# A change to a kernel

A Trainium2 kernel in raw Bass. Each change is traced through the code before it is run; then its result is given, and at the end why.

## The inputs

From the reference program:

~~~python
kernel_name = 'mk_xattn_ffn_d4_seqx_r8_530e8c'
~~~

The reference program's inputs, by name, type and shape:

~~~text
x: float32 [4, 256, 256]
itok_BxS_13_99985: int32 [4, 256]
ctx_2048: float32 [4, 256, 256]
L0_ffn_w1: float32 [682, 256]
L0_ffn_w3: float32 [682, 256]
L0_ffn_w2: float32 [256, 682]
L1_xattn_w: float32 [256]
L1_xattn_u: float32 [256]
L1_ffn_gate_weight: float32 [64, 256]
L1_ffn_inv_mapping: int32 [8, 8]
L1_ffn_mask_up_W: float32 [8, 256, 8]
L1_ffn_gate_W: float32 [8, 176, 256]
L1_ffn_gate_qa: float32 [8, 8, 8, 256]
L1_ffn_gate_qb: float32 [8, 8, 176, 8]
L1_ffn_gate_scale: float32 [8, 176]
L1_ffn_up_W: float32 [8, 176, 256]
L1_ffn_up_qa: float32 [8, 8, 8, 256]
L1_ffn_up_qb: float32 [8, 8, 176, 8]
L1_ffn_up_scale: float32 [8, 176]
L1_ffn_down_W: float32 [8, 256, 176]
L1_ffn_down_qa: float32 [8, 8, 8, 176]
L1_ffn_down_qb: float32 [8, 8, 256, 8]
L1_ffn_down_scale: float32 [8, 256]
L1_ffn_sh_gate_W: float32 [352, 256]
L1_ffn_sh_up_W: float32 [352, 256]
L1_ffn_sh_down_W: float32 [256, 352]
L2_xattn_Wq: float32 [256, 256]
L2_xattn_bq: float32 [256]
L2_xattn_Wkv: float32 [256, 512]
L2_xattn_bkv: float32 [512]
L2_xattn_Wp: float32 [256, 256]
L2_xattn_bp: float32 [256]
L2_ffn_w1: float32 [704, 256]
L2_ffn_w2: float32 [704, 256]
L2_ffn_w3: float32 [256, 704]
L3_xattn_Wq: float32 [256, 256]
L3_xattn_Wg: float32 [256, 256]
L3_xattn_bg: float32 [256]
L3_xattn_Wkv: float32 [512, 256]
L3_xattn_Wo: float32 [256, 256]
L3_ffn_gate_w: float32 [1024, 256]
L3_ffn_up_w: float32 [1024, 256]
L3_ffn_down_w: float32 [256, 1024]
~~~

## The kernel

This version passes the check below. Parts that the changes do not touch are left out, as marked.

~~~python
from contextlib import ExitStack
import math
import concourse.bass as bass
from concourse import mybir
ALU = mybir.AluOpType
ACT = mybir.ActivationFunctionType
AX = mybir.AxisListType
F32 = mybir.dt.float32
BF16 = mybir.dt.bfloat16
I32 = mybir.dt.int32
I16 = mybir.dt.int16
F16 = mybir.dt.float16
F32R = mybir.dt.float32r
P = 128
D = 256
# ... lines 16 to 19 left out
TT = TOK // P
# ... lines 21 to 33 left out
HEADS = 16
HD = D // HEADS
# ... lines 36 to 44 left out
def build(nc, a, out, stop=None):
# ... lines 46 to 49 left out
    with ExitStack() as ctx:
        def sb(name, shape, dt=F32):
            return ctx.enter_context(nc.sbuf_tensor(name, shape, dt))
        def sem(name):
            return ctx.enter_context(nc.semaphore(name))
        ps = ctx.enter_context(nc.psum_tensor("ps", [P, 8, 512], F32))
# ... lines 56 to 66 left out
        ident_b = sb("ident_b", [P, P], BF16)
# ... lines 68 to 164 left out
                  q=c([BATCH, SEQ + 1]), e1=c([BATCH, SEQ]), e2=c([BATCH, SEQ]), ev=c([BATCH, SEQ]),
                  no=c([BATCH, SEQ]), e3=c([BATCH, SEQ]), e4=c([BATCH, SEQ]), num=c([BATCH, SEQ]),
                  den=c([BATCH, SEQ]))
        c = Cut(0)
        masked = Cut(0)([2, 2, TOK], F32R)
        rt = dict(mx=c([TT]), sum=c([TT]), e=c([TT, NE]), sc=c([TT, NE + 2]), top=c([TT, 8]),
                  mr=c([TT, NE + 2]), wd=c([TT, NE]), wdT=c([TOK]), fl=c([TT, NE]), fm=c([TT, NE]),
                  gmx=c([TT * NF]), gt=c([TT, GATES]))
        moe = dict(xe=xc[:, 0], s=xc[:, 1], h=sq[:, 0, :], pack=sq[:, 1, :], wr=act_buf[:, :, :], sr=hid_buf[:, :, :],
                   aw=c([HALF]), xe_parts=c([TH, 2, KC, HALF], F32R))
        part_weights(slots[0])
        assert c.at / 256 <= 45.25
        c = Cut(0)
        q3 = c([TT, HEADS, 3, HD], BF16)
        k3 = c([TT, HEADS, 3, HD], BF16)
        k_end = c.at / 256
        q_s = c([HEADS, TOK], BF16)
        k_s = c([HEADS, TOK], BF16)
        v_tok = c([TT, D], F16)
        q_tok = c([TT, D])
        k_tok = c([TT, D])
        v_t = xc[:, :, :, :].rearrange("p h k t -> p (h k t)").rearrange("p (k t) -> p k t", k=KC)
        vn_t = sq[:, :, :].rearrange("p k t -> p (k t)").bitcast(BF16).rearrange("p (k t) -> p k t", k=KC)
        att_small = dict(amax=c([TT * HEADS]), inv=c([TT * HEADS]), sq=c([TT, HEADS]), sk=c([TT * HEADS]),
                         z=c([TT, HEADS]), rz=c([HEADS]), nm=c([3]), bias=c([3]), sv=c([KC]), vinv=c([KC]),
                         vmax=c([KC]), bvp=c([KC]), bpp=c([KC]), vout=c([KC]))
        c2 = Cut(0)
        wkv2 = c2([KC, 2 * D])
        wq2 = c2([KC, D])
        bq_row = c2([D], parts=1)
        bk_row = c2([D], parts=1)
        wp2 = hid_buf[:, 1, :].rearrange("p (k n) -> p k n", k=KC)
# ... lines 197 to 203 stand in the diff
        wt_l2 = [c([KC, H2], F32R), c([KC, H2], F32R), c([6, D], F32R)]
        lx_nat = [c([KC, D]), c([KC, D]), c([KC, D]), c([4, D])]
        lx_t = [c([KC, D]), c([KC, D]), c([KC, D]), c([KC, 2 * D])]
        c3 = Cut(c.at / 256)
        xn_parts["l2"] = [c3([KC, TOK], F32R) for _ in range(2)]
        hid_parts["l2"] = c3([3, 2, HALF], F32R)
        assert c3.at / 256 <= late_at
        kf = c([TT, D])
        v1 = c([TT, KC, P + 1])
        lx_min = c([2, D])
        lx_exp = c([2, D])
        bd = c([BATCH, KC, P])
        dd = c([BATCH, KC, P])
        bg = c([KC])
        lx_qmin = c([2, KC, SEQ])
        lx_q = c([2, KC, SEQ])
        lx_gate = c([2, KC, SEQ])
        lx_den = c([KC, SEQ])
        lx_o = c([2, KC, SEQ])
        wt_l3 = [c([KC, H3]), c([KC, H3]), c([8, D])]
        assert c.at / 256 <= late_at
        c = Cut(0)
        mxq = c([8 * D])
        mx_s = c([2, 64])
        xn_tok = c([TT, D])
        xq_t = c([KC, TOK])
        h_tok = c([2, H3])
        h_act = c([H3])
        hq_t = c([2, 8, P])
        x_tok = c([TT, D])
        res = c([2, D])
        dve_step, act_step, pool_step = sem("dve_step"), sem("act_step"), sem("pool_step")
        const_ready = sem("const_ready")
        load = {n: sem("load_" + n) for n in ("ctx", "x", "tid", "l0", "l1", "mu", "wku", "inv", "moe0", "moe1",
                                               "l2w", "l2x", "l2", "l3x", "bg", "l3")}
        turned, evac_act, evac_dve = sem("turned"), sem("evac_act"), sem("evac_dve")
        weights_fixed = sem("weights_fixed")
        x_ready = sem("x_ready")
        ln_mean, ln_xc, ln_sq, ln_var, ln_sd, ln_diag, ln_rows, xn_ready = (sem(n) for n in (
            "ln_mean", "ln_xc", "ln_sq", "ln_var", "ln_sd", "ln_diag", "ln_rows", "xn_ready"))
        hid_ready, act_ready, gated, hid_used, y_ready = (sem(n) for n in (
            "hid_ready", "act_ready", "gated", "hid_used", "y_ready"))
        xn_high, xn_low, hid_high, hid_low = (sem(n) for n in ("xn_high", "xn_low", "hid_high", "hid_low"))
        tern_part, tern_sum = sem("tern_part"), sem("tern_sum")
        mx_step = sem("mx_step")
        exp_in, exp_out = sem("exp_in"), sem("exp_out")
        wk_o, wk_e2, wk_p, wk_num = (sem(n) for n in ("wk_o", "wk_e2", "wk_p", "wk_num"))
        rt_logits, rt_wd, rt_wdt, rt_wdt_sb, rt_flat, rt_gt, rt_gatest, rt_gates_sb = (sem(n) for n in (
            "rt_logits", "rt_wd", "rt_wdt", "rt_wdt_sb", "rt_flat", "rt_gt", "rt_gatest", "rt_gates_sb"))
        moe_masked, moe_fixed, moe_turn_a, moe_turn_d, moe_ev_act, moe_ev_dve, slots_clear = (sem(n) for n in (
            "moe_masked", "moe_fixed", "moe_turn_a", "moe_turn_d", "moe_ev_act", "moe_ev_dve", "slots_clear"))
        moe_xh, moe_xl, moe_high = sem("moe_xh"), sem("moe_xl"), sem("moe_high")
        (moe_mu, moe_wrm, moe_srm, moe_xe, moe_wr, moe_sr, moe_a, moe_aw, moe_h, moe_s, moe_sm, moe_hg, moe_ad,
         moe_awd, moe_y, moe_x) = (sem(n) for n in (
             "moe_mu", "moe_wrm", "moe_srm", "moe_xe", "moe_wr", "moe_sr", "moe_a", "moe_aw", "moe_h", "moe_s",
             "moe_sm", "moe_hg", "moe_ad", "moe_awd", "moe_y", "moe_x"))
# ... lines 260 to 268 stand in the diff
            "lx_kv", "lx_min_r", "lx_exp_r", "lx_kf", "lx_v", "lx_sum", "lx_bd"))
        lx_qg, lx_qmin_r, lx_act, lx_qf, lx_att, lx_or, lx_x = (sem(n) for n in (
            "lx_qg", "lx_qmin_r", "lx_act", "lx_qf", "lx_att", "lx_or", "lx_x"))
        xt_turned, xt_copied, xq_ready, xq_turned, xq_copied = (sem(n) for n in (
            "xt_turned", "xt_copied", "xq_ready", "xq_turned", "xq_copied"))
        res_copied = sem("res_copied")
        m_gu, m_act, m_mul, m_h, m_ht, m_htc, m_o, m_res = (sem(n) for n in (
            "m_gu", "m_act", "m_mul", "m_h", "m_ht", "m_htc", "m_o", "m_res"))
        stored = [sem("stored_even"), sem("stored_odd")]
        groups = []
        def turn_in(rows, nat, dst, wait, fixed):
            full = rows // P
            todo = [(r, 2) for r in range(0, full - 1, 2)]
            if full % 2:
                todo.append((full - 1, 1))
            todo = [(r * P, [P] * n) for r, n in todo]
            if rows % P:
                todo.append((full * P, [rows % P]))
            for r0, ws in todo:
                turns = [(P, w, k * 256 + j * P, nat[0:w, r0 // P + j, k * P:(k + 1) * P])
                         for k in range(KC) for j, w in enumerate(ws)]
                n = sum(ws)
                groups.append((turns, [(dst[:, :, r0:r0 + n], P, 0, 256, n)], wait, fixed))
        def turn_out(cols, nat, dst, wait, fixed):
            full = cols // P
            for c0 in range(0, full, 2):
                n = min(2, full - c0)
                turns = [(P, P, j * 256 + r * P, nat[:, r, (c0 + j) * P:(c0 + j + 1) * P])
                         for j in range(n) for r in range(KC)]
                groups.append((turns, [(dst[:, c0:c0 + n, :], P, 0, 256, 256)], wait, fixed))
            if cols % P:
                w = cols % P
# ... lines 301 to 360 left out
        def copy_out(eng, name, dve, part=None):
            for g in part_of(name, part):
                if by_dve[g] != dve:
                    continue
                eng.wait_ge(turned, g + 1)
                for dst, m, col, step, n in groups[g][1]:
# ... lines 367 to 370 left out
                    else:
                        last = eng.activation(dst, src, ACT.Copy)
                last.then_inc(evac_dve if dve else evac_act, 1)
        def std_ffn(name, wts, h):
            ch = chunks(h)
            return dict(name=name, n=len(ch), rows=[w for _, w in ch],
                        w1=lambda k, i: wts[0][:, k, ch[i][0]:ch[i][0] + ch[i][1]],
                        w3=lambda k, i: wts[1][:, k, ch[i][0]:ch[i][0] + ch[i][1]],
                        w2=lambda i, o: wts[2][0:ch[i][1], i, o * P:(o + 1) * P])
        l0x = dict(name="l0x", n=4 * KC, rows=[P] * 4 * KC,
                   w1=lambda k, i: ctx_t[:, k, i * P:(i + 1) * P], w3=None,
                   w2=lambda i, o: ctx_t[:, i % KC, (i // KC) * SEQ + o * P:(i // KC) * SEQ + (o + 1) * P])
        l0 = std_ffn("l0", wt_l0, H0)
        l1 = std_ffn("l1", wt_l1, H1)
        l2 = std_ffn("l2", wt_l2, H2)
        unit = split_unit = 0
        for s in (l0x, l0, l1, l2):
            s["u0"], s["v0"] = unit, split_unit
            unit += TH * s["n"]
            s["split"] = s["name"] in SPLIT
            if s["split"]:
                split_unit += TH * s["n"]
        LN = dict(l0x=0, l0=1, wkv=2, l1=3, l2x=4, l2=5, l3x=6, l3=7)
        def ln_bank(name, h):
            return 4 if (name, h) in (("l0x", 0), ("l1", 0), ("l1", 1), ("l2", 0)) else 6
        INSIDE = dict(l0x=(("l0x", 1), ("l0", 0)), l0=(("l0", 1), ("wkv", 0)), l1=(None, ("l2x", 0)),
                      l2=(("l2", 1), ("l3x", 0)))
        def ln_steps(n):
            if n < 6:
                return dict(mean=0, xc=0, sq=1, var=1, sd=2, diag=2, rows=2, xn=2, parts=2)
            if n == 6:
                return dict(mean=1, xc=1, sq=2, var=2, sd=3, diag=3, rows=4, xn=5, parts=5)
            return dict(mean=1, xc=1, sq=2, var=3, sd=4, diag=4, rows=5, xn=6, parts=7)
        def head_by_dve(n):
            return n >= 2 * HEADS - 14 and n % 2 == 1
# ... lines 406 to 417 stand in the diff
            sp.dma_start(x_nat, a["x"].rearrange("b (c p) d -> p (b c) d", p=P)).then_inc(load["x"], 16)
            sp.dma_start(ctx_nat, a["ctx_2048"].rearrange("b (c p) d -> p (b c) d", p=P)).then_inc(load["ctx"], 16)
            sp.dma_start(tid, a["itok_BxS_13_99985"].rearrange("b s -> (b s)").partition_broadcast(P)
                         ).then_inc(load["tid"], 16)
            def rows_in(dst, src, s):
                full = src.shape[0] // P
                sp.dma_start(dst[:, 0:full, :], src[0:full * P, :].rearrange("(c p) d -> p c d", p=P)).then_inc(s, 16)
                if src.shape[0] % P:
                    sp.dma_start(dst[0:src.shape[0] % P, full, :], src[full * P:, :]).then_inc(s, 16)
            for w, n in zip(w_l0, ("L0_ffn_w1", "L0_ffn_w3", "L0_ffn_w2")):
                rows_in(w, a[n], load["l0"])
            for w, n in zip(w_l1, ("L1_ffn_sh_gate_W", "L1_ffn_sh_up_W", "L1_ffn_sh_down_W")):
                rows_in(w, a[n], load["l1"])
            sp.dma_start(gw_nat[0:NE, :], a["L1_ffn_gate_weight"]).then_inc(load["mu"], 16)
            for k in range(KC):
                sp.dma_start(mu_nat[:, k], a["L1_ffn_mask_up_W"][:, k * P:(k + 1) * P, :].rearrange("f p k -> p f k")
                             ).then_inc(load["mu"], 16)
            sp.dma_start(inv_row[0:NE], a["L1_ffn_inv_mapping"].rearrange("f k -> (f k)").partition_broadcast(NE)
                         ).then_inc(load["inv"], 16)
            for w, n in zip(w_l2, ("L2_ffn_w1", "L2_ffn_w2", "L2_ffn_w3")):
                rows_in(w, a[n], load["l2"])
            for w, n in zip(w_l3, ("L3_ffn_gate_w", "L3_ffn_up_w", "L3_ffn_down_w")):
                rows_in(w, a[n], load["l3"])
            def load_slot(f, s):
                b = slots[s]
                done = load[f"moe{s}"]
                f1 = bass.ds(f, 1)
                def go(dst, src, columns=False):
                    sp.dma_start(dst, src, allow_slow_non_contiguous=columns).then_inc(done, 16)
                for j, (w, qb, qa, sc) in enumerate((
                        ("L1_ffn_gate_W", "L1_ffn_gate_qb", "L1_ffn_gate_qa", "L1_ffn_gate_scale"),
                        ("L1_ffn_up_W", "L1_ffn_up_qb", "L1_ffn_up_qa", "L1_ffn_up_scale"))):
# ... lines 450 to 459 left out
                down = a["L1_ffn_down_W"][f1].rearrange("f (c p) d -> p (f c) d", p=P)
                go(b["d"][:, :, PACK:], down[:, :, 0:P])
                go(b["d"][:, :, 64:PACK], down[:, :, P:INNER])
                dqa = a["L1_ffn_down_qa"][f1].rearrange("f k r d -> (f k r) d")
                go(b["dqa"][0:64, PACK:], dqa[:, 0:P])
                go(b["dqa"][0:64, 64:PACK], dqa[:, P:INNER])
                for i in range(KC):
                    go(b["d"][:, i, 0:64].rearrange("p (k r) -> p k r", k=NK),
                       a["L1_ffn_down_qb"][f1, :, i * P:(i + 1) * P, :].rearrange("f k p r -> p (f k) r"))
                go(b["s_down"], a["L1_ffn_down_scale"][f1].rearrange("f (c p) -> p (f c)", p=P), True)
            sp.wait_ge(x_ready, 2 * LN["wkv"] + 2)
            for n, d in (("L1_xattn_w", wk["w"]), ("L1_xattn_u", wk["u"])):
                sp.dma_start(d, a[n].rearrange("(k p) -> p k", p=P),
                             allow_slow_non_contiguous=True).then_inc(load["wku"], 16)
            sp.wait_ge(slots_clear, 1)
            load_slot(0, 0)
            load_slot(1, 1)
            with sp.Fori(1, NF // 2) as pair:
                for s in range(2):
                    sp.wait_ge(moe_turn_a, pair * 4 + (2 * s - 2))
                    sp.wait_ge(moe_turn_d, pair * 4 + (2 * s - 2))
                    load_slot(pair * 2 + s, s)
            sp.wait_ge(moe_x, 2 * NF + 1)
            bkv = a["L2_xattn_bkv"]
            for d, w in ((wkv2, a["L2_xattn_Wkv"]), (wq2, a["L2_xattn_Wq"])):
                sp.dma_start(d, w.rearrange("(k p) n -> p k n", p=P)).then_inc(load["l2w"], 16)
            sp.dma_start(bq_row, a["L2_xattn_bq"].unsqueeze(0)).then_inc(load["l2w"], 16)
            sp.dma_start(bk_row, bkv[0:D].unsqueeze(0)).then_inc(load["l2w"], 16)
            sp.wait_ge(x_ready, 2 * LN["l2x"] + 2)
            sp.dma_start(wp2, a["L2_xattn_Wp"].rearrange("(k p) n -> p k n", p=P)).then_inc(load["l2x"], 16)
            sp.dma_start(att_small["bvp"], bkv[D:2 * D].rearrange("(k p) -> p k", p=P),
                             allow_slow_non_contiguous=True).then_inc(load["l2x"], 16)
# ... lines 492 to 502 stand in the diff
            sp.dma_start(bg, a["L3_xattn_bg"].rearrange("(k p) -> p k", p=P),
                             allow_slow_non_contiguous=True).then_inc(load["bg"], 16)
            rows = out.rearrange("b (c p) d -> (b c) p d", p=P)
            for t in range(TT):
                sp.wait_ge(m_res, t + 1)
                sp.dma_start(rows[t], res[:, t % 2, :]).then_inc(stored[t % 2], 16)
            for s in stored:
                sp.wait_ge(s, 16 * TT // 2)
        @block.gpsimd
        def _(pool):
            made = 0
            def step(ins):
                nonlocal made
                made += 1
                ins.then_inc(pool_step, 1)
                pool.wait_ge(pool_step, made)
            step(pool.memset(ones[:, :], 1.0))
            step(pool.memset(mean_w[:, :], 1.0 / D))
            step(pool.memset(eps_col[:, :], LN_EPS))
            step(pool.affine_select(out=ident[:, :], in_=ones[:, :], compare_op=ALU.is_equal, fill=0.0, base=0,
                                    pattern=[[-1, P]], channel_multiplier=1))
            step(pool.tensor_copy(ident_b[:, :], ident[:, :]))
            pool.sem_inc(const_ready, 1)
            hm = head_mask[:, :].rearrange("p (a b) -> p a b", a=P // HD)
            on = ones[:, :].rearrange("p (a b) -> p a b", a=P // HD)
            step(pool.affine_select(out=hm, in_=on, compare_op=ALU.is_ge, fill=0.0, base=0,
                                    pattern=[[-HD, P // HD], [0, HD]], channel_multiplier=1))
            step(pool.affine_select(out=hm, in_=hm, compare_op=ALU.is_ge, fill=0.0, base=HD - 1,
                                    pattern=[[HD, P // HD], [0, HD]], channel_multiplier=-1))
            g0 = group_mask[0:NE, :]
            step(pool.memset(group_mask, 1.0))
            step(pool.affine_select(out=g0, in_=g0, compare_op=ALU.is_ge, fill=0.0, base=0,
# ... lines 535 to 571 left out
        def _(pe):
            def mm(o, l, r, start, stop):
                return pe.matmul(o, l, r, start=start, stop=stop)
            def ln_mean_of(name, h):
# ... lines 576 to 580 left out
                for k in range(KC):
                    last = mm(ps[:, ln_bank(name, h), :], mean_w[:, :], x_t[:, k, tok(h)], k == 0, k == KC - 1)
                last.then_inc(ln_mean, 1)
            def ln_var_of(name, h):
# ... lines 585 to 588 left out
                for j in range(4):
                    for k in range(KC):
                        last = mm(ps[:, ln_bank(name, h) + 1, j:j + 1], sq[:, k, j * P:(j + 1) * P], mean_w[:, 0:1],
                                  k == 0, k == KC - 1)
                last.then_inc(ln_var, 1)
            def ln_rows_of(name, h):
                pe.wait_ge(ln_diag, 2 * LN[name] + h + 1)
                mm(ps[:, ln_bank(name, h) + 1, :], ones[:, :], rsd_diag[:, :, :].rearrange("p a b -> p (a b)"), True,
                   True).then_inc(ln_rows, 1)
            def ffn(s, between=None):
# ... lines 599 to 602 left out
                for h in range(TH):
# ... lines 604 to 610 left out
                    def down(i):
# ... lines 612 to 622 left out
                        for o in range(KC):
                            for part in hid:
                                last = mm(ps[:, 4 + o, :], s["w2"](i, o), part[0:r], i == 0 and part is hid[0],
                                          i == s["n"] - 1 and part is hid[-1])
                        last.then_inc(hid_used, 1)
                    for i in range(s["n"]):
# ... lines 629 to 633 left out
                        for j, w in enumerate([s["w1"], s["w3"]] if s["w3"] else [s["w1"]]):
                            for k in range(KC):
                                for x in xs:
                                    last = mm(ps[0:r, b + j, :], w(k, i), x[:, k, tok(h)], k == 0 and x is xs[0],
# ... lines 638 to 651 left out
            def ternary(n):
# ... lines 653 to 655 left out
                mm(ps[:, 7, 0:6], ones[:, :], tern_s[n - 1][:, 0:6], True, True).then_inc(tern_sum, 1)
# ... lines 657 to 711 left out
            for t in range(TT):
                for k in range(KC):
                    last = mm(ps[:, 0, t * NE:(t + 1) * NE], xn_t[:, k, t * P:(t + 1) * P], gw_t[:, k, :],
# ... lines 715 to 726 left out
            for t in range(TT):
                last = mm(ps[:, 3, t * NE:(t + 1) * NE], rt["wdT"][0:NE, t * P:(t + 1) * P], esel[0:NE, :], True, True)
# ... lines 729 to 734 left out
            def correction(f, s, h):
# ... lines 736 to 742 left out
                mm(ps[:, 7, :], rep_r[0:GATES, :], g[0], True, False)
                mm(ps[:, 7, :], rep_r[0:GATES, :], g[1], False, True).then_inc(moe_wrm, 1)
                for o in range(KC):
                    high, low = (mu_parts[0:GATES, j, o * P:(o + 1) * P] for j in range(2))
                    mm(ps[:, o, :], high, g[0], True, False)
                    mm(ps[:, o, :], high, g[1], False, False)
                    last = mm(ps[:, o, :], low, g[0], False, True)
                last.then_inc(moe_mu, 1)
                pe.wait_ge(moe_wr, n + 1)
                mm(ps[:, 7, :], sc_rep_r[0:GATES, :], g[0], True, False)
                mm(ps[:, 7, :], sc_rep_r[0:GATES, :], g[1], False, True).then_inc(moe_srm, 1)
            def in_parts(o, w, h, start, stop):
                m = w.shape[2] // KC
                for k in range(KC):
                    for i, j in ((0, 0), (0, 1), (1, 0)):
                        last = mm(o, w[:, i, k * m:(k + 1) * m], moe["xe_parts"][:, h, j, k, :],
# ... lines 759 to 767 left out
            def inner(f, s, h, last_expert):
# ... lines 769 to 780 left out
                mm(ps[:, 2, :], b["qbT"][0:64, :], aw[0:64, :], False, True).then_inc(moe_h, 1)
                mm(ps[:, 3, :], b["qbT"][64:128, :], aw[64:128, :], False, True).then_inc(moe_h, 1)
                mm(ps[0:PACK, 4, :], b["qb_restT"], aw, False, True).then_inc(moe_h, 1)
            def down_codes(f, s, h):
                n = f * 2 + h
                pe.wait_ge(moe_hg, n * 2 + 2)
                mm(ps[0:64, 2, :], slots[s]["dqaT"], moe["h"], True, False)
                mm(ps[0:64, 2, :], slots[s]["dqa_restT"][64:PACK, :], moe["pack"][64:PACK, :], False, True
                   ).then_inc(moe_ad, 1)
            def result_first(f, s, h):
                n = f * 2 + h
                pe.wait_ge(moe_x, n + 1)
                for o in range(KC):
                    mm(ps[:, 5 + o, :], slots[s]["dT"][:, o * P:(o + 1) * P], moe["h"], True, False)
            def result_second(f, s, h):
                n = f * 2 + h
                pe.wait_ge(moe_awd, n + 1)
                for o in range(KC):
                    last = mm(ps[:, 5 + o, :], slots[s]["packT"][0:PACK, o * P:(o + 1) * P], moe["pack"][0:PACK, :],
# ... lines 800 to 827 left out
            for n in range(2 * TT):
# ... lines 829 to 839 left out
                for k in range(KC):
                    mm(o, src[:, k, t * P:(t + 1) * P], w[:, k, 0:D], k == 0, False)
                mm(o, ones[0:1, :], row, False, True).then_inc(pj_ready, 1)
            for h in range(TH):
                for o in range(KC):
                    n = 2 * h + o
                    bnk = (4, 5, 6, 7)[n]
                    for k in range(KC):
                        last = mm(ps[:, bnk, :], wkv2[:, k, D + o * P:D + (o + 1) * P], ctx_t[:, k, tok(h)],
                                  k == 0, k == KC - 1)
                    last.then_inc(v_ready, 1)
            for n in range(2 * HEADS):
                src = (k3, q3)[n // HEADS]
                if n % HEADS == 0:
                    pe.wait_ge(qk_split, 2 + 2 * (n // HEADS))
                if n >= 2:
                    pe.wait_ge(head_copied, n - 1)
                else:
                    pe.wait_ge(pj_used, 2 * TT)
                o = ps[:, n % 2, :].bitcast(BF16)
                for t in range(TT):
                    last = pe.transpose(o[0:3 * HD, t * P:(t + 1) * P],
                                        src[:, t, n % HEADS].rearrange("p a b -> p (a b)"), ident_b[:, :])
                last.then_inc(head_turned, 1)
            pe.wait_ge(vn_ready, 1)
            for k in range(KC):
                o = ps[:, 2 + k, :].bitcast(BF16)
                for t in range(TT):
                    last = pe.transpose(o[:, t * P:(t + 1) * P], vn_t[:, k, t * P:(t + 1) * P], ident_b[:, :])
                last.then_inc(vn_turned, 1)
            pe.wait_ge(head_copied, 2 * HEADS)
            pe.wait_ge(v_copied, KC)
            def scores(u):
                t, i = divmod(u, HEADS)
                if u >= 3:
                    pe.wait_ge(att_exp, u - 2)
                for kh in range(2):
# ... lines 877 to 896 stand in the diff
                for k in range(KC):
                    for j in range(4):
                        last = pe.transpose(ps[:, 2 * h + k, j * P:(j + 1) * P],
                                            o_tok[:, 4 * h + j, k * P:(k + 1) * P], ident[:, :])
                    last.then_inc(ot_turned, 1)
            for h in range(TH):
                pe.wait_ge(ot_copied, 2 * h + 2)
                for o in range(KC):
                    for k in range(KC):
                        last = mm(ps[:, 4 + 2 * h + o, :], wp2[:, k, o * P:(o + 1) * P], o_t[:, k, tok(h)],
                                  k == 0, k == KC - 1)
                last.then_inc(att_done, 1)
            pe.wait_ge(x_ready, 2 * LN["l2"] + 2)
            ln_mean_of("l2", 0)
            pe_turn(pe, "l2", (0, 2))
            ln_var_of("l2", 0)
            ln_rows_of("l2", 0)
            pe_turn(pe, "l2", (1, 2))
            evacuated(pe, marks["l2"][1])
            ffn(l2)
            pe_turn(pe, "lx")
            evacuated(pe, marks["lx"][1])
            ln_mean_of("l3x", 1)
            for t in range(TT):
                if t == TT // 2:
                    ln_var_of("l3x", 1)
                    ln_rows_of("l3x", 1)
                if t >= 2:
                    pe.wait_ge(lx_kf, t - 1)
                    pe.wait_ge(lx_v, t - 1)
                for j in range(2):
                    for k in range(KC):
                        last = mm(ps[:, 2 * j + t % 2, 0:D], ctx_t[:, k, t * P:(t + 1) * P],
# ... lines 930 to 933 left out
            for b in range(BATCH):
                for m in range(KC):
                    for j in range(2):
                        t = 2 * b + j
                        last = mm(ps[:, b, m * (P + 1):(m + 1) * (P + 1)], kf[:, t, m * P:(m + 1) * P], v1[:, t, m, :],
# ... lines 939 to 944 left out
            def query_and_gate(b):
# ... lines 946 to 948 left out
                for j in range(2):
                    for o in range(KC):
                        for k in range(KC):
                            last = mm(ps[:, j, o * SEQ:(o + 1) * SEQ], lx_t[j][:, k, o * P:(o + 1) * P],
# ... lines 953 to 955 left out
            for b in range(BATCH):
                pe.wait_ge(lx_qf, b + 1)
                for j, w in enumerate((bd, dd)):
                    for m in range(KC):
                        last = mm(ps[:, 2 + j, m * SEQ:(m + 1) * SEQ], w[:, b, m, :], lx_q[:, b % 2, m, :], True, True)
# ... lines 961 to 967 left out
                for o in range(KC):
                    for k in range(KC):
                        last = mm(ps[:, 4, o * SEQ:(o + 1) * SEQ], lx_t[2][:, k, o * P:(o + 1) * P],
# ... lines 971 to 1000 left out
            def gate_up(t):
# ... lines 1002 to 1004 left out
                for i in range(4):
                    j, c2_ = divmod(i, 2)
                    for k in range(KC):
                        last = mm(ps[:, i, :], xq_t[:, k, t * P:(t + 1) * P],
# ... lines 1009 to 1021 left out
            def down(t):
# ... lines 1023 to 1025 left out
                for k in range(8):
                    last = mm(ps[:, 6, 0:D], hq_t[:, t % 2, k, :], wt_l3[2][:, k, :], k == 0, k == 7)
# ... lines 1028 to 1040 left out
        def _(act):
# ... lines 1042 to 1052 left out
            def ln_high(name, h):
                if name in SPLIT:
                    act.wait_ge(xn_ready, 2 * LN[name] + h + 1)
                    act.activation(xn_parts[name][0][:, :, tok(h)], xn_t[:, :, tok(h)], ACT.Copy).then_inc(xn_high, 1)
            def hidden_high(s, h, i):
# ... lines 1058 to 1061 left out
                act.activation(hid_parts[s["name"]][0:r, v % 3, 0, :], hid_buf[0:r, u % 2, :], ACT.Copy
# ... lines 1063 to 1108 left out
            def copy_first(f, s):
                b = slots[s]
                act.wait_ge(moe_turn_a, f * 2 + 1)
                act.activation(b["qaT"][:, 0, :], ps[:, 1, 0:256], ACT.Copy)
                act.activation(b["dqa_restT"][0:PACK], ps[0:PACK, 1, 320:384], ACT.Copy)
                act.activation(b["dqaT"], ps[:, 1, 256:320], ACT.Copy).then_inc(moe_ev_act, 1)
            def copy_second(f, s):
                b = slots[s]
                act.wait_ge(moe_turn_a, f * 2 + 2)
                act.activation(b["restT"][:, 0, :], ps[:, 1, 0:KC * PACK], ACT.Copy)
                act.activation(b["qbT"], ps[:, 1, 256:384], ACT.Copy)
                act.activation(b["qb_restT"], ps[:, 1, 384:384 + PACK], ACT.Copy).then_inc(moe_ev_act, 1)
# ... lines 1121 to 1125 left out
            act.activation(rt["wdT"][0:NE, :].rearrange("p (a b) -> p a b", a=2), ps[0:NE, 1:3, :], ACT.Copy
# ... lines 1127 to 1130 left out
            act.activation(gate_parts[0:GATES, 0, :].rearrange("p (a b) -> p a b", a=2), ps[0:GATES, 1:3, :],
                           ACT.Copy).then_inc(rt_gates_sb, 1)
            def spread(f, s, h):
                n = f * 2 + h
                act.wait_ge(moe_wrm, n + 1)
                act.activation(moe["wr"][:, h, :], ps[:, 7, :], ACT.Copy).then_inc(moe_wr, 1)
                act.wait_ge(moe_srm, n + 1)
                act.activation(moe["sr"][:, h, :], ps[:, 7, :], ACT.Copy).then_inc(moe_sr, 1)
            def x_high(f, s, h):
                act.wait_ge(moe_xe, f * 2 + (h + 1))
                act.activation(moe["xe_parts"][:, h, 0], moe["xe"], ACT.Copy).then_inc(moe_xh, 1)
# ... lines 1142 to 1151 left out
                if not final:
                    (copy_first, copy_second)[h](f + 1, 1 - s)
            spread(0, 0, 0)
            x_high(0, 0, 0)
            with act.Fori(0, NF // 2 - 1) as pair:
                for s in range(2):
                    for h in range(TH):
                        unit(pair * 2 + s, s, h, False)
            for f in (NF - 2, NF - 1):
                for h in range(TH):
                    unit(f, f % 2, h, f == NF - 1)
            ffn(l1, ACT.Silu)
            ln_sq_of("l2x", 1)
            for n in range(2 * TT):
                t = n % TT
                if n == 2:
                    ln_sd_of("l2x", 1)
                act.wait_ge(pj_ready, n + 1)
                if n < TT:
                    act.activation(k_tok[:, t, :], ps[:, n % 4, 0:D], ACT.Copy).then_inc(pj_used, 1)
                else:
                    act.activation(q_tok[:, t, :], ps[:, n % 4, 0:D], ACT.Copy, scale=1.0 / math.sqrt(HD)
                                   ).then_inc(pj_used, 1)
            for n in range(2 * HEADS):
                if not head_by_dve(n):
                    act.wait_ge(head_turned, n + 1)
                    if n and head_by_dve(n - 1):
                        act.wait_ge(head_copied, n)
                    dst = (k_s, q_s)[n // HEADS]
                    act.activation(dst[0:3 * HD, n % HEADS, :], ps[0:3 * HD, n % 2, :].bitcast(BF16), ACT.Copy
                                   ).then_inc(head_copied, 1)
            def exponentials(u):
# ... lines 1184 to 1195 stand in the diff
            ln_high("l2", 0)
            copy_out(act, "l2", False, (1, 2))
            ffn(l2, ACT.Sigmoid)
            copy_out(act, "lx", False)
            ln_sq_of("l3x", 1)
            for t in range(TT):
                if t == TT // 2:
                    ln_sd_of("l3x", 1)
                act.wait_ge(lx_kv, 2 * t + 2)
                act.activation(v1[:, t, :, 0:P], ps[:, 2 + t % 2, 0:D].rearrange("p (m n) -> p m n", m=KC), ACT.Copy
                               ).then_inc(lx_v, 1)
                act.wait_ge(lx_min_r, t + 1)
                if t >= 2:
                    act.wait_ge(lx_kf, t - 1)
                act.activation(lx_exp[:, t % 2, :], lx_min[:, t % 2, :], ACT.Exp).then_inc(lx_exp_r, 1)
            act.wait_ge(load["bg"], 16)
            for b in range(BATCH):
                act.wait_ge(lx_qmin_r, b + 1)
                act.activation(lx_qmin[:, b % 2], lx_qmin[:, b % 2], ACT.Exp).then_inc(lx_act, 1)
                act.wait_ge(lx_qg, 2 * b + 2)
                if b >= 2:
                    act.wait_ge(lx_or, b - 1)
                for o in range(KC):
                    last = act.activation(lx_gate[:, b % 2, o, :], ps[:, 1, o * SEQ:(o + 1) * SEQ], ACT.Sigmoid,
                                          bias=bg[:, o:o + 1])
                last.then_inc(lx_act, 1)
                copy_out(act, "l3", False, (b, BATCH))
            for h in range(TH):
                ln_sq_of("l3", h)
                ln_sd_of("l3", h)
            for n in range(4, 8):
                h, k = divmod(n - 4, 2)
                act.wait_ge(xt_turned, n + 1)
                act.activation(x_tok[:, 4 * h:4 * h + 4, k * P:(k + 1) * P],
                               ps[:, n - 4, :].rearrange("p (t d) -> p t d", t=4), ACT.Copy).then_inc(res_copied, 1)
            for n in range(4):
                h, k = divmod(n, 2)
                act.wait_ge(xq_turned, n + 1)
                act.activation(xq_t[:, k, tok(h)], ps[:, 4 + k, :], ACT.Copy).then_inc(xq_copied, 1)
# ... lines 1235 to 1239 left out
            def hidden_copied(t):
# ... lines 1241 to 1243 left out
                act.activation(hq_t[:, t % 2].rearrange("p a b -> p (a b)").rearrange("p (a b) -> p a b", a=2), ps[:, 4:6, :],
                               ACT.Copy).then_inc(m_htc, 1)
# ... lines 1246 to 1251 left out
        def _(dve):
# ... lines 1253 to 1259 left out
            def b3(v, n):
                return v.unsqueeze(2).to_broadcast([P, v.shape[1], n])
# ... lines 1262 to 1370 left out
            def mx_quant(v, power, scale, back, n, step):
# ... lines 1372 to 1376 left out
                step(TTN(v, v, b3(back, MX_BLOCK), ALU.mult))
# ... lines 1378 to 1381 left out
                return TTN(v, v, b3(scale, MX_BLOCK), ALU.mult)
# ... lines 1383 to 1494 left out
            step(TTN(R["e"], lg, b3(R["mx"], NE), ALU.subtract))
# ... lines 1496 to 1500 left out
            step(TTN(R["sc"][:, :, 0:NE], R["e"], b3(R["sum"], NE), ALU.mult))
# ... lines 1502 to 1515 left out
            step(TTN(fm, fm, b3(R["gmx"], NK), ALU.subtract))
# ... lines 1517 to 1611 left out
            A = att_small
            ln_diag_of("l2x", 1)
            ln_xn_of("l2x", 1)
            def split_heads(is_q, h):
                dve.wait_ge(pj_used, is_q * TT + 4 * h + 4)
                half = slice(4 * HEADS * h, 4 * HEADS * (h + 1))
                s_ = (A["sq"].rearrange("p t h -> p (t h)") if is_q else A["sk"])[:, half]
                amax, inv = A["amax"][:, half], A["inv"][:, half]
                v = (q_tok if is_q else k_tok)[:, 4 * h:4 * h + 4, :].rearrange("p t (h d) -> p (t h) d", d=HD)
# ... lines 1621 to 1624 left out
                step(TTN(v, v, b3(inv, HD), ALU.mult))
# ... lines 1626 to 1629 left out
                else:
                    step(TS(v, v, ROUND, ROUND, ALU.add, ALU.subtract))
                    step(TTN(v, v, b3(s_, HD), ALU.mult))
# ... lines 1633 to 1644 left out
            for h in range(TH):
                for o in range(KC):
                    dve.wait_ge(v_ready, 2 * h + o + 1)
                    step(TS(v_t[:, o, tok(h)], ps[:, 4 + 2 * h + o, :], A["bvp"][:, o:o + 1], None, ALU.add))
            step(dve.tensor_reduce(A["vmax"], v_t, AX.X, ALU.max, apply_absolute_value=True))
            step(TS(A["sv"], A["vmax"], 1.0 / 127.0, 1e-8, ALU.mult, ALU.max))
            step(dve.reciprocal(A["vinv"], A["sv"]))
            for o in range(KC):
                step(TS(v_t[:, o, :], v_t[:, o, :], A["vinv"][:, o:o + 1], ROUND, ALU.mult, ALU.add))
            TS(vn_t, v_t, ROUND, None, ALU.subtract).then_inc(vn_ready, 1)
            for n in range(2 * HEADS):
                if head_by_dve(n):
                    dve.wait_ge(head_turned, n + 1)
                    dve.wait_ge(head_copied, n)
                    dst = (k_s, q_s)[n // HEADS]
                    dve.tensor_copy(dst[0:3 * HD, n % HEADS, :], ps[0:3 * HD, n % 2, :].bitcast(BF16)
                                    ).then_inc(head_copied, 1)
            for k in range(KC):
                dve.wait_ge(vn_turned, k + 1)
                dve.tensor_copy(v_tok[:, :, k * P:(k + 1) * P],
                                ps[:, 2 + k, :].bitcast(BF16).rearrange("p (t d) -> p t d", t=TT)).then_inc(v_copied, 1)
            def row_bias(u):
                t, i = divmod(u, HEADS)
                b = u % 3
                dve.wait_ge(att_s, u + 1)
                dve.tensor_reduce(A["nm"][:, b:b + 1], ps[:, score_banks(u), :], AX.XY, ALU.max, negate=True
                                  ).then_inc(att_max, 1)
                dve.wait_ge(att_max, u + 1)
                TS(A["bias"][:, b:b + 1], A["nm"][:, b:b + 1], A["sq"][:, t, i:i + 1],
                   math.log(255.0), ALU.mult, ALU.add).then_inc(att_bias, 1)
            def tile_out(t):
                dve.wait_ge(att_v, (t + 1) * HEADS)
# ... lines 1677 to 1687 stand in the diff
                h, k = divmod(n, 2)
                dve.wait_ge(ot_turned, n + 1)
                TS(o_t[:, k, tok(h)], ps[:, n, :], A["sv"][:, k:k + 1], None, ALU.mult).then_inc(ot_copied, 1)
            for h in range(TH):
                dve.wait_ge(att_done, h + 1)
                for o in range(KC):
                    last = STT(x_t[:, o, tok(h)], ps[:, 4 + 2 * h + o, :], A["bpp"][:, o:o + 1], x_t[:, o, tok(h)],
                               ALU.add, ALU.add)
                    if o == 0:
                        step(last)
                last.then_inc(x_ready, 1)
            ln_xc_of("l2", 0)
            copy_out(dve, "l2", True, (0, 2))
            ln_diag_of("l2", 0)
            ln_xn_of("l2", 0)
            ln_low("l2", 0)
            copy_out(dve, "l2", True, (1, 2))
            ffn(l2, gate_std)
            copy_out(dve, "lx", True)
            ln_xc_of("l3x", 1)
            step(dve.memset(v1[:, :, :, P:P + 1], 1.0))
            for t in range(TT):
                if t == TT // 2:
                    ln_diag_of("l3x", 1)
                    ln_xn_of("l3x", 1)
                dve.wait_ge(lx_kv, 2 * t + 1)
                if t >= 2:
                    dve.wait_ge(lx_exp_r, t - 1)
                TS(lx_min[:, t % 2, :], ps[:, t % 2, 0:D], 0.0, None, ALU.min).then_inc(lx_min_r, 1)
                dve.wait_ge(lx_exp_r, t + 1)
                STT(kf[:, t, :], ps[:, t % 2, 0:D], 0.0, lx_exp[:, t % 2, :], ALU.max, ALU.add).then_inc(lx_kf, 1)
            for b in range(BATCH):
# ... lines 1720 to 1817 left out
~~~

## The check

Each version is built for the chip and then run in the instruction-level simulator with its race detector on. The run must end, and the outputs must be finite and agree with the reference within bounds. A version can fail by a data race, a semaphore race, a deadlock, NaN or inf, wrong values, a read of memory that it has not written, or a refusal by the build. The simulator fills memory that was never written with NaN and refuses most reads of bytes that still belong to an earlier tile.

## Change 1, to the kernel above

~~~diff
--- before.py
+++ after.py
@@ -197,7 +197,7 @@
         assert c.at / 256 <= late_at
         c2 = Cut(0)
         att_y = xc[:, :, :, :].rearrange("p h k t -> p (h k t)").bitcast(I16).rearrange("p (s t) -> p s t", t=TOK)
-        att_yt = c2([4, TT, P], I16)
+        att_yt = c2([8, TT, P], I16)
         assert c2.at / 256 <= k_end
         o_tok, o_t = q_tok, k_tok.rearrange("p a b -> p (a b)").rearrange("p (k t) -> p k t", k=KC)
         c = Cut(0)
@@ -260,9 +260,10 @@
         pj_ready, pj_used, v_ready, qk_split, head_turned, head_copied = (sem(n) for n in (
             "pj_ready", "pj_used", "v_ready", "qk_split", "head_turned", "head_copied"))
         vn_ready, vn_turned, v_copied = sem("vn_ready"), sem("vn_turned"), sem("v_copied")
-        att_s, att_max, att_bias, att_exp, att_v, att_o_used = (
-            sem(n) for n in ("att_s", "att_max", "att_bias", "att_exp", "att_v", "att_o_used"))
-        att_t = [sem(f"att_t{i}") for i in range(4)]
+        att_s, att_max, att_bias, att_exp, att_v, att_o_used, att_pe_turned, att_pe_copied = (
+            sem(n) for n in ("att_s", "att_max", "att_bias", "att_exp", "att_v", "att_o_used", "att_pe_turned",
+                             "att_pe_copied"))
+        att_t = [sem(f"att_t{i}") for i in range(7)]
         att_rz = sem("att_rz")
         ot_turned, ot_copied, att_done = sem("ot_turned"), sem("ot_copied"), sem("att_done")
         lx_kv, lx_min_r, lx_exp_r, lx_kf, lx_v, lx_sum, lx_bd = (sem(n) for n in (
@@ -406,12 +407,21 @@
         def tok(h):
             return slice(h * HALF, (h + 1) * HALF)
         UNITS = TT * HEADS
-        VALUES_LAG = 4
+        VALUES_LAG = 6
         SUBNORMAL = 2.0 ** 24
         def score_banks(u):
             return slice(2 * (u % 3), 2 * (u % 3) + 2)
+        def by_pe(u):
+            return u % 8 == 7
+        def values_after(u):
+            v = u - VALUES_LAG
+            if v < 0 or (v % HEADS == 0 and v):
+                return []
+            return [v - 1, v] if v % HEADS == 1 and v > 1 else [v]
+        def probs_read(u):
+            return (att_pe_turned, u // 8 + 1) if by_pe(u) else (att_t[u % 8], 16 * (u // 8 + 1))
         def turned_back(u):
-            return att_t[u % 4], 16 * (u // 4 + 1)
+            return (att_pe_copied, u // 8 + 1) if by_pe(u) else (att_t[u % 8], 16 * (u // 8 + 1))
         block = ctx.enter_context(nc.Block())
         @block.sync
         def _(sp):
@@ -492,11 +502,13 @@
             sp.dma_start(att_small["bpp"], a["L2_xattn_bp"].rearrange("(k p) -> p k", p=P),
                              allow_slow_non_contiguous=True).then_inc(load["l2x"], 16)
             for u in range(UNITS):
+                if by_pe(u):
+                    continue
                 sp.wait_ge(att_exp, u + 1)
-                if u >= 4:
-                    sp.wait_ge(att_v, u - 3)
-                sp.dma_start_transpose(att_yt[:, u % 4].bitcast(BF16), att_y[:, u % 4, :].bitcast(BF16)
-                                       ).then_inc(att_t[u % 4], 16)
+                if u >= 8:
+                    sp.wait_ge(att_v, u - 7)
+                sp.dma_start_transpose(att_yt[:, u % 8].bitcast(BF16), att_y[:, u % 4, :].bitcast(BF16)
+                                       ).then_inc(att_t[u % 8], 16)
             sp.wait_ge(x_ready, 2 * LN["l2"] + 2)
             for w, n in zip(lx_nat, ("L3_xattn_Wq", "L3_xattn_Wg", "L3_xattn_Wo", "L3_xattn_Wkv")):
                 rows_in(w, a[n], load["l3x"])
@@ -877,20 +889,31 @@
                     last = mm(ps[:, 2 * (u % 3) + kh, :], q_s[0:3 * HD, i, t * P:(t + 1) * P],
                               k_s[0:3 * HD, i, kh * 512:(kh + 1) * 512], True, True)
                 last.then_inc(att_s, 1)
+            def probs_turned(u):
+                pe.wait_ge(att_exp, u + 1)
+                if u >= 8:
+                    pe.wait_ge(att_pe_copied, u // 8)
+                y = att_y[:, u % 4, :].bitcast(BF16)
+                for k in range(TT):
+                    last = pe.transpose(ps[:, 7, :].bitcast(BF16)[:, k * P:(k + 1) * P], y[:, k * P:(k + 1) * P],
+                                        ident_b[:, :])
+                last.then_inc(att_pe_turned, 1)
             def values(u):
                 t, j = divmod(u, HEADS)
                 pe.wait_ge(*turned_back(u))
-                if j == 0 and t >= 2:
-                    pe.wait_ge(att_o_used, t - 1)
+                if j == 0 and t:
+                    pe.wait_ge(att_o_used, t)
                 for k in range(TT):
-                    last = mm(ps[:, 6 + t % 2, j * HD:(j + 1) * HD], att_yt[:, u % 4, k, :].bitcast(F16),
+                    last = mm(ps[:, 6, j * HD:(j + 1) * HD], att_yt[:, u % 8, k, :].bitcast(F16),
                               v_tok[:, k, j * HD:(j + 1) * HD], k == 0, k == TT - 1)
                 last.then_inc(att_v, 1)
             for u in range(UNITS + VALUES_LAG):
                 if u < UNITS:
                     scores(u)
-                if u >= VALUES_LAG:
-                    values(u - VALUES_LAG)
+                if 3 <= u < UNITS + 3 and by_pe(u - 3):
+                    probs_turned(u - 3)
+                for v in values_after(u):
+                    values(v)
             pe.wait_ge(att_o_used, TT)
             pe.wait_ge(load["l2x"], 16 * 3)
             for h in range(TH):
@@ -1184,12 +1207,21 @@
                 t, i = divmod(u, HEADS)
                 act.wait_ge(att_bias, u + 1)
                 if u >= 4:
-                    act.wait_ge(*turned_back(u - 4))
+                    act.wait_ge(*probs_read(u - 4))
                 act.activation(att_y[:, u % 4, :].rearrange("p (a b) -> p a b", a=2), ps[:, score_banks(u), :], ACT.Exp,
                                bias=att_small["bias"][:, u % 3:u % 3 + 1], scale=att_small["sq"][:, t, i:i + 1],
                                accum_out=att_small["z"][:, t, i:i + 1]).then_inc(att_exp, 1)
-            for u in range(UNITS):
-                exponentials(u)
+            def probs_copy(u):
+                act.wait_ge(att_pe_turned, u // 8 + 1)
+                if u >= 8:
+                    act.wait_ge(att_v, u - 7)
+                act.activation(att_yt[:, u % 8].rearrange("p a b -> p (a b)"), ps[:, 7, :].bitcast(I16), ACT.Copy
+                               ).then_inc(att_pe_copied, 1)
+            for u in range(UNITS + 2):
+                if u < UNITS:
+                    exponentials(u)
+                if u >= 2 and by_pe(u - 2):
+                    probs_copy(u - 2)
             ln_sq_of("l2", 0)
             copy_out(act, "l2", False, (0, 2))
             ln_sd_of("l2", 0)
@@ -1677,11 +1709,11 @@
                 dve.reciprocal(A["rz"], A["z"][:, t, :]).then_inc(att_rz, 1)
                 dve.wait_ge(att_rz, t + 1)
                 STT(o_tok[:, t, :].rearrange("p (h d) -> p h d", d=HD),
-                    ps[:, 6 + t % 2, 0:D].rearrange("p (h d) -> p h d", d=HD), SUBNORMAL, b3(A["rz"], HD),
+                    ps[:, 6, 0:D].rearrange("p (h d) -> p h d", d=HD), SUBNORMAL, b3(A["rz"], HD),
                     ALU.mult, ALU.mult).then_inc(att_o_used, 1)
             for u in range(UNITS):
                 row_bias(u)
-                if HEADS <= u < UNITS and u % HEADS == HEADS // 2:
+                if HEADS <= u < UNITS and u % HEADS == VALUES_LAG:
                     tile_out(u // HEADS - 1)
             tile_out(TT - 1)
             for n in range(4):
~~~

### Trace

1. Hunks in order.
- Layout: `att_yt` goes from 4 to 8 I16 slots at `Cut(0)`.
- Semaphores: `att_pe_turned` and `att_pe_copied` are new, and `att_t` grows to 7.
- Helpers: lag 4→6, with `by_pe`, `values_after` and `probs_read`; `turned_back` is now modulo 8.
- sync: skips u%8==7, slot u%8, reuse wait `att_v >= u-7`.
- PE: `probs_turned` writes bank 7, and all output tiles use bank 6.
- ACT: `probs_read(u-4)` gates the exp, and `probs_copy` moves bank 7 to slot 7.
- DVE: reads bank 6, with `tile_out` at u%16==6.

2. Space. Scores cover 2×512 keys and `TOK` is 1024, so TT=8. `att_yt` is 8·8·128·2 = 16384 bytes. `q3` and `k3` are 8·16·3·16·2 = 12288 bytes each, so `k_end` is 24 KiB and the assert holds. The new slots 4 to 7 lie at 8–16 KiB over `q3`/`k3`. The last readers there are the head transposes. PE then does `pe.wait_ge(head_copied, 2 * HEADS)` before scores(0), and every writer of a slot waits on `att_exp` or `att_pe_turned`, both downstream. `wkv2`, `wq2` and the two bias rows fill bytes 0–8 KiB and are read by PE earlier still. Overlays such as `wt_l2` are filled after PE's `x_ready` wait for l2, after attention.

3. Semaphore count. The printed names add up to about 138 before and 143 after, against 256 in hardware. Indices into `att_t` are 0..6 because u%8==7 takes the other branch in both helpers.

4. Does every value unit run once? UNITS=128, and the loop runs to u=133.
- u=6 gives [0], u=7 gives [1], u=21 gives [15].
- u=22 has v=16 and gives []; u=23 gives [16,17].
- u=118 gives [], u=119 gives [112,113], u=133 gives [127].

All 128 units appear in order, so `att_v` counts them correctly.

5. Can bank 6 be written under the DVE read? After row_bias(22), tile_out(0) waits `att_v >= 16`, met by values(15) at PE trip 21. Trip 22 issues no values. Trip 23 begins values(16) with `if j == 0 and t: pe.wait_ge(att_o_used, t)`, t=1, and only the final DVE read increments it. Later tiles repeat this; tile 7 waits for 7. The whole-bank clearing by `k == 0` touches no open group, since each 8-matmul group finishes before the next starts.

6. Does tile 0's drain deadlock? row_bias(22) needs scores(22), which needs `att_exp` 20. Neither depends on values(16). values(16) needs tile_out(0), which needs values(15). values(15) needs `att_pe_copied >= 2`; ACT gives that after exp(17), whose inputs are scores(17) and row_bias(17). No cycle.

7. First PE-turned unit, u=7. PE trip 10: scores(10) waits `att_exp >= 8`, then probs_turned(7) waits for the same count. ACT trip 9: exp(9), then probs_copy(7) waits `att_pe_turned >= 1`. ACT blocks there with `att_exp` already 10, so PE trip 10 can proceed. Before that, values(3) at trip 9 needs only transpose 3. exp(11) needs `att_pe_turned >= 1`, already given.

8. Middle, u=23: probs_turned at PE trip 26 waits `att_pe_copied >= 2`, which is copy 15. probs_copy(23), after exp(25), waits `att_v >= 16`, so values(15) has finished reading slot 7. DMA(24) waits `att_v >= 17`, given at PE trip 23; exp(28) needs DMA(24). PE trip 23 requires only `att_exp` 21. Still acyclic.

9. Last, u=127: PE trip 130 satisfies `u < UNITS + 3`; ACT trip 129 lies within `range(UNITS + 2)`. values(127) at trip 133 waits `att_pe_copied >= 16`, the sixteenth copy. tile_out(7) then runs.

10. Is `att_y` overwritten early? Slot 3 alternates between DMA units (3, 11) and PE units (7, 15). exp(7) waits `att_t[3] >= 16`; exp(11) waits `att_pe_turned >= 1`, attached to the last transpose. The Trainium skill's TensorE page says matmuls start and complete in program order, so one increment covers all eight transposes.

11. Does a DMA semaphore mix two transfers? `att_t[0]` is used by u=0 and u=8. DMA(8) waits `att_exp >= 9` and `att_v >= 1`. The former means ACT has passed its wait in exp(4), the latter that values(0) has passed its own. Two transfers never overlap on one semaphore; each wait sees the full 16.

12. Bank 7. Its earlier user is the V projection; DVE reads it before `vn_ready`, and PE waits for that. Each new turn waits for the previous copy. The output projection later writes banks 4–7 after `att_o_used >= 8`, which follows values(127) and hence copy 127. Scores keep banks 0–5. No two engines meet in bank 7.

13. Layout and legality. The DMA path leaves slot[p,k,q] = y[q,128k+p], as the matmul indexes it. Each PE transpose writes y[:,128k:128k+128] transposed to bf16 columns 128k.., the same order. Eight blocks of 256 bytes fill exactly one 2 KiB bank. Unit step and even aligned runs are the form in which the PSUM page says each 2-byte element lands at its own address. Input, identity and output are all bf16. ACT reads PSUM as I16 and writes SBUF, both allowed.

14. Do the bit patterns survive? `att_y` holds integers 0..255 stored as I16, read later as F16 subnormals. The transpose sees them as bf16 subnormals, multiples of 2^-133, which fp32 can represent; none is NaN or inf. The skill says transposes write the input dtype uncast, but does not say whether subnormals are kept. The copy takes I16 to I16, and 0..255 is exact in fp32, so that stage avoids subnormals. A flush would lose one head in eight, but no printed line indicates one.

15. Small buffers. bias[u%3] is rewritten after scores(u), which waited for exp(u-3). `rz` for tile t follows `att_v` of that tile, downstream of `att_o_used >= t`, so the former reader is done. `z` is complete: exp(16t+15) precedes values(16t+15).

16. Weighing. No race, cycle or size fault follows from the changed lines. The riskiest new access is ACT's write of `att_yt` slot 7, closed by `act.wait_ge(att_v, u - 7)`, with bank 7 reuse closed by `pe.wait_ge(att_pe_copied, u // 8)`. The residual doubt is subnormal handling in the bf16 transpose, which would give wrong values. The forecast is a pass.

Verdict before the run: it passes the check (chance of passing: 82 in 100).

### Result

The version passed the check. It also gave the right result on a Trainium2 chip.

## Why change 1 passed

A near version deadlocked:

~~~text
DeadlockException: Deadlock detected!
simulate(): machine quiescent with 52 timeline(s) still parked — deadlock:
  core 0 I-2590: parked on SemWait { wait: SyncWait { sync_type: semaphore, id: 199, ant_name: Some("att_o_used"), wait_mode: sem_ge_imm, wait_value: Some(1), wait_reg: None }, receive_overhead_ns: 29 }
  core 0 I-2609: parked on Devic
~~~

From that version to this one:

~~~diff
--- before.py
+++ after.py
@@ -414,4 +414,9 @@
         def by_pe(u):
             return u % 8 == 7
+        def values_after(u):
+            v = u - VALUES_LAG
+            if v < 0 or (v % HEADS == 0 and v):
+                return []
+            return [v - 1, v] if v % HEADS == 1 and v > 1 else [v]
         def probs_read(u):
             return (att_pe_turned, u // 8 + 1) if by_pe(u) else (att_t[u % 8], 16 * (u // 8 + 1))
@@ -908,6 +913,6 @@
                 if 3 <= u < UNITS + 3 and by_pe(u - 3):
                     probs_turned(u - 3)
-                if u >= VALUES_LAG:
-                    values(u - VALUES_LAG)
+                for v in values_after(u):
+                    values(v)
             pe.wait_ge(att_o_used, TT)
             pe.wait_ge(load["l2x"], 16 * 3)
@@ -1709,5 +1714,5 @@
             for u in range(UNITS):
                 row_bias(u)
-                if HEADS <= u < UNITS and u % HEADS == VALUES_LAG + 1:
+                if HEADS <= u < UNITS and u % HEADS == VALUES_LAG:
                     tile_out(u // HEADS - 1)
             tile_out(TT - 1)
~~~

The riskiest place is the handover of bank 6 between tiles. Both tiles now use it, so `values(16)` must wait for `att_o_used` 1, which only `tile_out(0)` gives.

In this version DVE runs `tile_out(0)` after `row_bias(22)`, by `u % HEADS == VALUES_LAG`. That needs `scores(22)`, which PE issues in trip 22. It also needs `att_v` 16, which `values(15)` gives in trip 21. `values_after(22)` is empty, so `values(16)` comes in trip 23, after `scores(23)`.

The near version ran `values(u - VALUES_LAG)` in every trip with `u >= VALUES_LAG` and had `== VALUES_LAG + 1`. PE then stopped in trip 22 at `values(16)`, while `tile_out(0)` stood behind `row_bias(23)`. That needs `scores(23)`, behind the stopped wait on PE's in-order stream. The message shows the wait parked: `att_o_used`, `wait_value: Some(1)`. It does not name the engine or the other end; `values(16)` on PE is the only printed wait for that value, and the rest of the cycle follows from the code.

By the code, either edit alone breaks this cycle: the earlier `tile_out`, or the later `values(16)` (each alone not run). The deciding rule, from the code: the increment that a PE wait needs must not depend on work that PE issues after that wait.

The trace in hindsight. Steps 5 and 6 decided it: they follow `values(16)`, `tile_out(0)`, `row_bias(22)` and `scores(22)` and find no cycle, which is the real risk.

Step 8 is false in "PE trip 23 requires only `att_exp` 21". That is the wait of `scores(23)`; the same trip issues `values(16)` and `values(17)`, which also wait for `att_t[0]` 48, `att_o_used` 1 and `att_t[1]` 48. The omitted `att_o_used` wait is the one on which the near version hung. Steps 5 and 6 cover it, so the outcome stands.

Step 14 is partly false in "The transpose sees them as bf16 subnormals": bf16 has 7 mantissa bits, so only the bit patterns 1 to 127 are subnormals, while 128 to 255 are normal numbers of the first binade. All are still multiples of 2^-133, as the step says, and a flush would lose only the patterns 1 to 127. Step 14 left open whether the bf16 transpose keeps subnormals. The pass in the simulator and the right result on the chip settle that for this kernel's values.

To carry over. When a change makes tiles share one accumulator bank or lengthens the lag, find the loop trip where the producer first waits for the drain. Then check that everything the drain needs, including other work issued by the same engine, comes before that wait.
